# A change to a kernel

A Trainium2 kernel in raw Bass. Each change is traced through the code before it is run; then its result is given, and at the end why.

## The inputs

From the reference program:

~~~python
kernel_name = 'mk_seq_preln_d1_jaxref_r4_332231'
_drawn_inputs = setup_inputs
def setup_inputs(seed: int=0):
    np.random.seed(seed)
    _w = jnp.asarray
    def _L0_attn_setup():
        import jax, jax.numpy as jnp
        import numpy as np
        B, S, QD = (2, 1024, 512)
        H, D = (32, 64)
        INNER = H * D
        key = jax.random.key(seed)
        ks = jax.random.split(key, 6)
        scale = 1.0 / np.sqrt(QD)
        return {'hidden_states': jax.random.normal(ks[0], (B, S, QD), dtype=jnp.float32), 'Wq': jax.random.normal(ks[1], (QD, INNER), dtype=jnp.float32) * scale, 'Wk': jax.random.normal(ks[2], (QD, INNER), dtype=jnp.float32) * scale, 'Wv': jax.random.normal(ks[3], (QD, INNER), dtype=jnp.float32) * scale, 'Wo': jax.random.normal(ks[4], (INNER, QD), dtype=jnp.float32) * (1.0 / np.sqrt(INNER)), 'bo': jax.random.normal(ks[5], (QD,), dtype=jnp.float32) * 0.01}
    _L0_attn_in = _L0_attn_setup()
    def _L0_ffn_setup():
        import jax, jax.numpy as jnp
        import numpy as np
        E, TOP_K, D, H = (8, 2, 512, 352)
        B, S = (2, 512)
        key = jax.random.key(seed)
        ks = jax.random.split(key, 8)
        x = jax.random.normal(ks[0], (B, S, D), dtype=jnp.float32)
        gate_w = jax.random.normal(ks[1], (E, D), dtype=jnp.float32) * (1.0 / np.sqrt(D))
        gate_b = jax.random.normal(ks[2], (E,), dtype=jnp.float32) * 0.01
        bias = jnp.zeros((E,), dtype=jnp.float32)
        w1 = jax.random.normal(ks[3], (E, H, D), dtype=jnp.float32) * (1.0 / np.sqrt(D))
        b1 = jax.random.normal(ks[4], (E, H), dtype=jnp.float32) * 0.01
        w2 = jax.random.normal(ks[5], (E, D, H), dtype=jnp.float32) * (1.0 / np.sqrt(H))
        b2 = jax.random.normal(ks[6], (E, D), dtype=jnp.float32) * 0.01
        return {'x': x, 'gate_w': gate_w, 'gate_b': gate_b, 'bias': bias, 'w1': w1, 'b1': b1, 'w2': w2, 'b2': b2}
    _L0_ffn_in = _L0_ffn_setup()
    _d = {'L0_attn_hidden_states': _L0_attn_in['hidden_states'], 'L0_attn_Wq': _L0_attn_in['Wq'], 'L0_attn_Wk': _L0_attn_in['Wk'], 'L0_attn_Wv': _L0_attn_in['Wv'], 'L0_attn_Wo': _L0_attn_in['Wo'], 'L0_attn_bo': _L0_attn_in['bo'], 'L0_ffn_gate_w': _L0_ffn_in['gate_w'], 'L0_ffn_gate_b': _L0_ffn_in['gate_b'], 'L0_ffn_bias': _L0_ffn_in['bias'], 'L0_ffn_w1': _L0_ffn_in['w1'], 'L0_ffn_b1': _L0_ffn_in['b1'], 'L0_ffn_w2': _L0_ffn_in['w2'], 'L0_ffn_b2': _L0_ffn_in['b2']}
    _x0 = _d['L0_attn_hidden_states']
    _d['L0_attn_hidden_states'] = jax.random.normal(jax.random.fold_in(jax.random.key(seed), 1), (1, 2048, 512), dtype=_x0.dtype)
    del _x0
    return _d
def setup_inputs(seed=0):
    import zlib
    import numpy as np
    out = dict(_drawn_inputs(seed))
    spreads = {'L0_ffn_bias': (0.0, 0.1)}
    factors = {'L0_ffn_b1': 8.0, 'L0_ffn_b2': 8.0}
    for name, (base, spread) in spreads.items():
        noise = np.random.default_rng([zlib.crc32(name.encode()), seed]).standard_normal(out[name].shape)
        drawn = base * np.exp(spread * noise) if base else spread * noise
        out[name] = jnp.asarray(drawn.astype(out[name].dtype))
    for name, factor in factors.items():
        out[name] = (out[name] * factor).astype(out[name].dtype)
    return out
~~~

## The kernel

This version passes the check below. Parts that the changes do not touch are left out, as marked.

~~~python
from contextlib import ExitStack
import concourse.bass as bass
from concourse import mybir
F32 = mybir.dt.float32
F32R = mybir.dt.float32r
# ... lines 6 to 11 stand in the diff
AX_X = mybir.AxisListType.X
ds = bass.ds
P = 128
T = 2048
D = 512
INNER = 2048
HD = 64
NT = T // P
FB = D // P
CW = 512
NC = INNER // CW
# ... lines 23 to 25 left out
E = 8
H = 352
EH = E * H
HB = 3
HR = H - 2 * P
W1T = EH // P
NS = T * 2 // P + E - 1
TW = NS + 1
EROWS = T // P + 1
MROWS = E * EROWS + 1
FAR = 1e30
EPS = 1e-5
KB = 1024
# ... lines 39 to 49 stand in the diff
    xn = sb("xn", NT * D, 64 * KB)
# ... lines 51 to 59 left out
    at = sb("at", FB * CW, 168 * KB)
# ... lines 61 to 81 left out
    x_in = sb("x_in", D, 170 * KB)
# ... lines 83 to 89 stand in the diff
    ident = sb("ident", P, M0)
    ones = sb("ones", P, M0 + 512, F32R)
# ... lines 92 to 115 left out
    slot_token = sb("slot_token", TW, M0 + 7072, I32)
    slot_gate = sb("slot_gate", TW, M0 + 7232)
    tile_expert = sb("tile_expert", TW, M0 + 7392, I32)
# ... lines 119 to 124 stand in the diff
    w2_lo = sb("w2_lo", E * HB * D, 136 * KB, F32R)
# ... lines 126 to 132 stand in the diff
    meta_in = sb("meta_in", 2 * P, M0 + 3072)
    R2 = 196 * KB
    used = [R2]
    def small_sb(name, cols, dt=F32):
        at_ = used[0]
        used[0] += -(-(2 if dt is BF16 else 4) * cols // 32) * 32
        assert used[0] <= R2 + 4 * KB
        return sb(name, cols, at_, dt)
# ... lines 141 to 147 left out
    before = small_sb("before", P, BF16)
# ... lines 149 to 155 left out
    slot_i = [small_sb(f"slot_i{b}", 2, I32) for b in range(2)]
    vals = [small_sb(f"vals{b}", 4) for b in range(2)]
# ... lines 158 to 165 stand in the diff
    add_iota = sb("add_iota", TW, AT_END + 320, I32)
    n_e = small_sb("n_e", E)
    same2 = sb("same2", 2, AT_END + 480)
    add_after = sb("add_after", NS, M0 + 6656, I32)
    add_last = sb("add_last", 1, M0 + 6976, I32)
    far = sb("far", TW, M0 + 6816)
# ... lines 172 to 184 stand in the diff
        def pb(name, n=1):
            return ctx.enter_context(nc.psum_tensor(name, [P, n * 512], F32))
        def sem(name):
            return ctx.enter_context(nc.semaphore(name))
        pA = pb("pA", 4)
        pK = pb("pK", 2)
        pT = pb("pT", 1)
        pX = pb("pX", 1)
# ... lines 193 to 202 left out
        s_wq = [sem(f"s_wq{i}") for i in range(NC)]
# ... lines 204 to 227 left out
        wk_lo_ready = sem("wk_lo_ready")
# ... lines 229 to 251 left out
        q_put = sem("q_put")
# ... lines 253 to 259 left out
        xb_ready = sem("xb_ready")
# ... lines 261 to 267 stand in the diff
        score_put = sem("score_put")
        score_ready = sem("score_ready")
        dump_stored = sem("dump_stored")
# ... lines 271 to 280 left out
        w_put = sem("w_put")
        w_hi_ready = sem("w_hi_ready")
        w_lo_ready = sem("w_lo_ready")
# ... lines 284 to 298 left out
        experts_ready = sem("experts_ready")
        after_ready = sem("after_ready")
        meta_put = sem("meta_put")
        ids_ready = sem("ids_ready")
        far_ready = sem("far_ready")
# ... lines 304 to 312 stand in the diff
        h_ready = sem("h_ready")
        hT_put = sem("hT_put")
        hT_ready = sem("hT_ready")
        hT_hi_ready = sem("hT_hi_ready")
        hT_lo_ready = sem("hT_lo_ready")
# ... lines 318 to 320 left out
        WSTEPS = W1T + E * HB
        w_bank = lambda k: (pK, pK, pA, pA, pA, pA)[k % 6][:, (0, 1, 0, 1, 2, 3)[k % 6] * 512:((0, 1, 0, 1, 2, 3)[k % 6] + 1) * 512]
        PE_STEPS = [*range(4), 11, 15, 19, 22, 25, 31, 37]
        W1_SUBS = sum(k < W1T for k in PE_STEPS)
        DVE_STEPS = [k for k in range(WSTEPS) if k not in PE_STEPS]
# ... lines 326 to 341 left out
        by8 = lambda a: a.rearrange("p (n e) -> p n e", e=E)
        tiles_of, up_to, spare, past = (small[:, i * E:(i + 1) * E] for i in range(4))
        blocks = lambda a: a[:, :].rearrange("p (f n) -> p f n", f=FB)
        gw_bank = (pA[:, 0:512], pA[:, 512:1024], gw_late[:, 2 * D:3 * D])
# ... lines 346 to 356 stand in the diff
                sp.dma_start(wk_in[:, :].rearrange("p (f n) -> p f n", f=FB),
                             Wk[:, c * CW:(c + 1) * CW].rearrange("(f p) n -> p f n", p=P)).then_inc(s_wk, 16)
# ... lines 359 to 368 left out
# ... lines 369 to 377 stand in the diff
            def load_pair(n, b):
                sp.dma_start(wv_in[:, b * D:(b + 1) * D].rearrange("p (f n) -> p f n", f=FB),
                             Wv[:, ds(n * P, P)].rearrange("(f p) n -> p f n", p=P)).then_inc(s_wv[b], 16)
                sp.dma_start(wo_in[:, b * D:(b + 1) * D], Wo[ds(n * P, P), :]).then_inc(s_wv[b], 16)
            load_pair(0, 0)
            load_pair(1, 1)
            sp.wait_ge(wk_lo_ready, NC * FB)
            load_wq(0)
            sp.wait_ge(xnT_ready, NT)
            for g in range(4):
# ... lines 388 to 393 stand in the diff
# ... lines 394 to 416 left out
            sp.dma_start(meta_rows[0:P, :], meta_src[:, :]).then_inc(meta_filled, 16)
# ... lines 418 to 424 stand in the diff
            def next_xnT(t):
                sp.wait_ge(xnT_hi_ready, t + (NC * NT + 2))
                sp.wait_ge(xnT_lo_ready, t + (NC * NT + 2))
                if not isinstance(t, int) or t + 2 < NT:
                    sp.dma_start(xnT_in[:, :], xnT_dram[ds(t + 2, 1)].rearrange("a p n -> (a p) n")).then_inc(s_xnTin, 16)
# ... lines 430 to 435 left out
            def tile_io(t):
                if not (isinstance(t, int) and t == 1):
                    next_xnT(t)
                sp.wait_ge(x2_ready, t)
# ... lines 440 to 447 stand in the diff
            load_w1(0, 4, s_w1a)
# ... lines 449 to 456 left out
            sp.wait_ge(q_put, NC * NT - 3)
            load_w1(6, 10, s_w1b)
            sp.wait_ge(q_put, NC * NT - 2)
# ... lines 460 to 467 stand in the diff
            load_w1(15, 16, s_w1c)
            load_w2(0)
            load_w2(1)
            sp.wait_ge(dots_done, E * (NT - 2))
            load_w1(17, W1T, s_w1c)
            sp.wait_ge(o_put, NC * NT)
            load_w1(16, 17, s_w1c)
            sp.wait_ge(x2_ready, NT)
# ... lines 476 to 498 stand in the diff
            pool.wait_ge(pool_own, 1)
            pool.affine_select(ident[:, :], ident[:, :], pattern=[[-1, P]], base=0, channel_multiplier=1,
# ... lines 501 to 506 left out
            def link(ins):
                linked[0] += 1
# ... lines 509 to 514 stand in the diff
                pool.tensor_tensor(wv_lo[:, b], wv_in[:, b], f(wv_hi[:, b]), ALU.subtract).then_inc(wv_lo_ready, 1)
# ... lines 516 to 524 left out
            pool.memset(zero[:, :], 0.0).then_inc(zero_ready, 1)
# ... lines 526 to 546 left out
            link(pool.affine_select(tri8[:, :].rearrange("p (a b) -> p a b", a=E), tri8[:, :].rearrange("p (a b) -> p a b", a=E),
                                    pattern=[[1, E], [-1, E]], base=0, channel_multiplier=0,
# ... lines 549 to 559 stand in the diff
            def step(r, i, ins):
# ... lines 561 to 577 left out
            def put_slots(r, b):
# ... lines 579 to 581 left out
                step(r, 4, pool.tensor_tensor(pair2(prod), pair2(hot[b]), over2(slot8[b]), ALU.mult))
                step(r, 5, pool.tensor_tensor(pair2(prod)[:, :, 0:4], pair2(prod)[:, :, 0:4], pair2(prod)[:, :, 4:8], ALU.add))
# ... lines 584 to 613 stand in the diff
                if i == NS - 1:
                    last = pool.value_load(add_last[0:1, 0:1], min_val=16, max_val=16 * NS)
                    pool.wait_ge(s_add[i % 2], last)
# ... lines 617 to 625 left out
                rows = y_last[:, :] if i == NS - 1 else y[:, i % 2 * D:(i % 2 + 1) * D]
                pool.indirect_dma_start(out, bass.IndirectOffsetOnAxis(slot_token[:, i:i + 1].bitcast(U32), 0),
                                        rows, None, bounds_check=T - 1, oob_is_err=False,
                                        compute_op=ALU.add).then_inc(s_add[i % 2], 16)
            def put_b2(e):
                pool.tensor_copy(w2_in[e][:, :].rearrange("p (f n) -> p f n", f=FB)[:, :, H:H + 1],
                                 b2T[:, e * FB:(e + 1) * FB].unsqueeze(2)).then_inc(b2_put, 1)
# ... lines 633 to 638 stand in the diff
            def tab(ins):
                tabled[0] += 1
                ins.then_inc(table_step, 1)
                pool.wait_ge(table_step, tabled[0])
            def fold(a, n):
                while n > 1:
                    n //= 2
                    tab(pool.tensor_tensor(a[:, :, 0:n], a[:, :, 0:n], a[:, :, n:2 * n], ALU.add))
            pool.wait_ge(x2_ready, NT)
# ... lines 648 to 654 stand in the diff
# ... lines 655 to 665 left out
            pool.indirect_dma_start(meta_in[:, :], None, meta_rows, bass.IndirectOffsetOnAxis(meta_row[:, :].bitcast(U32), 0)
                                    ).then_inc(s_metain, 16)
# ... lines 668 to 686 stand in the diff
            tab(pool.tensor_scalar(padt[:, 0:NS], padt[:, 0:NS], E - 0.5, None, ALU.is_ge))
            tab(pool.tensor_tensor(same[:, 0:NS - 1], same[:, 0:NS - 1], padt[:, 1:NS], ALU.add))
# ... lines 689 to 691 left out
            tab(pool.tensor_tensor(same2[:, 0:1], same2[:, 1:2], padt[:, NS - 1:NS], ALU.add))
            tab(pool.tensor_scalar(same2[:, 1:2], same2[:, 0:1], 1.0, -16.0, ALU.min, ALU.mult))
# ... lines 694 to 703 stand in the diff
            pool.dma_reset()
        @block.scalar
        def _(act):
            def split_wk(c, b):
# ... lines 708 to 712 left out
                nc.scalar.copy(wk_hi[:, at_:at_ + CW], wk_in[:, b * CW:(b + 1) * CW]).then_inc(wk_hi_ready, 1)
# ... lines 714 to 716 left out
            def put_xnT(t):
                act.wait_ge(xnT_put, t + 1)
                nc.scalar.copy(xnT[:, ds(t * D, D)], pT[:, :]).then_inc(xnT_ready, 1)
# ... lines 720 to 965 left out
# ... lines 966 to 971 stand in the diff
                act.wait_ge(w_sub_put, PE_STEPS.index(k) + 1)
                src, rows, dst = w_step(k, w1_lo, w2_lo, w_bank(k))
                nc.scalar.copy(dst, src).then_inc(w_act_ready, 1)
            act.wait_ge(o_put, NC * NT)
# ... lines 976 to 987 left out
            for k in range(6, WSTEPS - 2):
# ... lines 989 to 1038 stand in the diff
                dve.wait_ge(sqrt_ready, n + 1)
                nc.vector.reciprocal(rs[:, 1:2], rs[:, 0:1]).then_inc(rstd_step, 1)
                dve.wait_ge(rstd_step, 4 * n + 1)
                nc.vector.tensor_scalar(rs[:, 2:3], mv[:, 1:2], EPS, rs[:, 1:2], ALU.add, ALU.mult).then_inc(rstd_step, 1)
                dve.wait_ge(rstd_step, 4 * n + 2)
                nc.vector.tensor_scalar(rs[:, 3:4], rs[:, 2:3], rs[:, 1:2], -0.5, ALU.mult, ALU.mult).then_inc(rstd_step, 1)
                dve.wait_ge(rstd_step, 4 * n + 3)
                nc.vector.tensor_scalar(rs[:, 4:5], rs[:, 3:4], 1.5, rs[:, 1:2], ALU.add, ALU.mult).then_inc(rstd_step, 1)
# ... lines 1047 to 1057 left out
            def normalize1(t):
                newton_rstd(t)
                normalize(xn[:, ds(t * D, D)], xn[:, ds(t * D, D)]).then_inc(xn_ready, 1)
            def lo(dst, src, hi):
                return nc.vector.tensor_tensor(dst, src, f(hi), ALU.subtract)
# ... lines 1063 to 1190 left out
            def dve_qsT(m, b):
                dve.wait_ge(qsT_hi_ready, m + 1)
                s = slice(b * CW, (b + 1) * CW)
                lo(qsT_lo[:, s], pA[:, (2 + b) * 512:(3 + b) * 512], qsT_hi[:, s]).then_inc(qsT_lo_ready, 1)
            def dve_qx(t, b):
                dve.wait_ge(xnT_hi_ready, t + (NC * NT + 1))
                s = slice(b * D, (b + 1) * D)
                lo(xnT_lo[:, s], xnT_in[:, :], xnT_hi[:, s]).then_inc(xnT_lo_ready, 1)
            def residual(t):
# ... lines 1200 to 1203 left out
                o = pA[:, 512:1024] if isinstance(t, int) and t == 1 else pX[:, :]
                nc.vector.tensor_tensor(x2[:, :], o, xb[:, :], ALU.add).then_inc(x2_ready, 1)
# ... lines 1206 to 1224 stand in the diff
                    dve.wait_ge(score_put, 1 if t == 0 else 2)
                    s, dots_of = scores_pe[:, :], pT[:, 0:E]
                else:
                    dve.wait_ge(dots_done, E * t)
# ... lines 1229 to 1240 left out
                nc.vector.tensor_copy(topi[:, ds(t * E, E)], topi8[:, :]).then_inc(top_kept, 1)
# ... lines 1242 to 1351 left out
            def w_lo(k):
                dve.wait_ge(w_hi_ready, k + 1)
                src, rows, dst = w_step(k, w1_lo, w2_lo, w_bank(k))
# ... lines 1355 to 1359 left out
            def tiles_per_expert():
# ... lines 1361 to 1368 left out
                v.tensor_tensor(c8, by8(tri8[:, :]), many(tiles_of, E), ALU.mult).then_inc(tiles_step, 1)
# ... lines 1370 to 1379 left out
            v.tensor_copy(slot_token[:, :], pX[:, 0:TW]).then_inc(ids_ready, 1)
            v.tensor_copy(far[:, :], pX[:, TW:2 * TW]).then_inc(far_ready, 1)
            lo_steps(META_AT, WSTEPS - 2)
            def hT_fill():
                dve.wait_ge(w_put, WSTEPS)
                v.memset(hT[96:128, 2 * P:3 * P], 0.0).then_inc(hT_ones, 1)
                dve.wait_ge(hT_ones, 1)
                v.memset(hT[96:97, 2 * P:3 * P], 1.0).then_inc(hT_ones, 1)
# ... lines 1388 to 1433 stand in the diff
        def _(pe):
            def three(dst, lhs, rhs, start, stop):
                nc.tensor.matmul(dst, lhs[0], rhs[0], start=start, stop=False)
                nc.tensor.matmul(dst, lhs[0], rhs[1], start=False, stop=False)
                return nc.tensor.matmul(dst, lhs[1], rhs[0], start=False, stop=stop)
            def two(pair, at, n):
                return (pair[0][:, at:at + n] if isinstance(at, int) else pair[0][:, ds(at, n)],
                        pair[1][:, at:at + n] if isinstance(at, int) else pair[1][:, ds(at, n)])
            pe.wait_ge(ident_ready, 1)
            def transpose_xn(t, b):
# ... lines 1444 to 1446 left out
                for i in range(FB):
                    last = nc.tensor.transpose(pT[:, i * P:(i + 1) * P], xn[:, t * D + i * P:t * D + (i + 1) * P], ident[:, :])
                last.then_inc(xnT_put, 1)
            def project_k(n, c, b):
# ... lines 1451 to 1453 left out
                for i in range(FB):
                    if isinstance(n, int) and n == 0:
                        pe.wait_ge(wk_lo_ready, i + 1)
                    last = three(pK[:, b * 512:(b + 1) * 512], two((xnT_hi, xnT_lo), b * D + i * P, P),
                                 two((wk_hi, wk_lo), c * (FB * CW) + i * CW, CW), i == 0, i == FB - 1)
                last.then_inc(kproj_done, 1)
            def accumulate_at(n, b, start=False, stop=False):
                pe.wait_ge(xn_lo_ready, n + 1)
                pe.wait_ge(k_lo_ready, n + 1)
                for i in range(FB):
                    last = three(pA[:, i * 512:(i + 1) * 512], two((xn_hi, xn_lo), b * D + i * P, P),
# ... lines 1465 to 1533 left out
            def project_q(m, t, c, b):
# ... lines 1535 to 1543 left out
                for i in range(FB):
                    last = three(pK[:, bank * 512:(bank + 1) * 512], two((xnT_hi, xnT_lo), b * D + i * P, P),
# ... lines 1546 to 1555 left out
            def times_m(m, c, b, o):
# ... lines 1557 to 1559 left out
                for j in range(CB):
                    last = three(o, two((qsT_hi, qsT_lo), b * CW + j * P, P),
# ... lines 1562 to 1573 left out
            def transpose_xn2(t):
                pe.wait_ge(xn2_ready, t + 1)
                for i in range(FB):
                    last = nc.tensor.transpose(pT[:, i * P:(i + 1) * P], xn2[:, i * P:(i + 1) * P], ident[:, :])
# ... lines 1578 to 1695 left out
            def subtract_hi(k):
                pe.wait_ge(w_hi_ready, k + 1)
                raw(k, False)
                dst, rows, hi = w_step(k, w1_hi, w2_hi, w_bank(k))
# ... lines 1700 to 1726 left out
            def meta_transpose():
# ... lines 1728 to 1730 left out
                nc.tensor.transpose(pX[:, TW:2 * TW], m[:, :, 1], ident[0:TW, 0:TW]).then_inc(meta_put, 1)
            for k in range(16, WSTEPS - 2):
                w_transpose(k)
                if k - 2 in PE_STEPS:
# ... lines 1735 to 1762 stand in the diff
                if not (isinstance(i, int) and (i == 0 or i >= NS - 2)):
                    pe.wait_ge(y_ready, i)
                for n in range(HB):
# ... lines 1766 to 1768 left out
                    last = three(y_bank(i), hs, (w2_hi[0:w, ds(at_, D)], w2_lo[0:w, ds(at_, D)]),
                                 n == 0, n == HB - 1)
# ... lines 1771 to 1796 stand in the diff
            pe_y(NS - 3, 0, expert(NS - 3))
            pe_hT(NS - 1)
# ... lines 1799 to 1818 left out
~~~

## The check

Each version is built for the chip and then run in the instruction-level simulator with its race detector on. The run must end, and the outputs must be finite and agree with the reference within bounds. A version can fail by a data race, a semaphore race, a deadlock, NaN or inf, wrong values, a read of memory that it has not written, or a refusal by the build. The simulator fills memory that was never written with NaN and refuses most reads of bytes that still belong to an earlier tile.

## Change 1, to the kernel above

~~~diff
--- before.py
+++ after.py
@@ -6,6 +6,7 @@
 BF16 = mybir.dt.bfloat16
 F16 = mybir.dt.float16
 I32 = mybir.dt.int32
+U16 = mybir.dt.uint16
 U32 = mybir.dt.uint32
 ALU = mybir.AluOpType
 ACT = mybir.ActivationFunctionType
@@ -39,11 +40,11 @@
 BASE = 16512
 def block_kernel(nc, x, Wq, Wk, Wv, Wo, bo, gate_w, gate_b, gbias, w1, b1, w2, b2, out):
     xnT_dram = nc.dram_tensor("xnT_dram", (NT, P, D), F32, kind="Internal").ap()
-    xn2_dram = nc.dram_tensor("xn2_dram", (T + P, D), F32, kind="Internal").ap()
+    xr_dram = nc.dram_tensor("xr_dram", (MROWS * P, 2 * D), U16, kind="Internal").ap()
     meta_dram = nc.dram_tensor("meta_dram", (MROWS * P, 2), F32, kind="Internal").ap()
     meta_rows = meta_dram.rearrange("(r p) v -> r (p v)", p=P)
     def sb(name, cols, at, dt=F32, parts=P):
-        assert at + (2 if dt in (BF16, F16) else 4) * cols <= 229344 - BASE, name
+        assert at + (2 if dt in (BF16, F16, U16) else 4) * cols <= 229344 - BASE, name
         return nc.alloc_sbuf_tensor_at(name, [parts, cols], dt, offset=BASE + at)
     wk_hi = sb("wk_hi", FB * INNER, 0, F32R)
     wk_lo = sb("wk_lo", FB * INNER, 32 * KB, F32R)
@@ -83,7 +84,9 @@
     xb = sb("xb", D, 172 * KB)
     x2 = sb("x2", D, 174 * KB)
     xn2 = sb("xn2", D, 176 * KB)
-    gprod = [sb("gprod0", D, 178 * KB), sb("gprod1", D, 201 * KB)]
+    xp = sb("xp", 2 * D, 178 * KB, U16)
+    xp_last = sb("xp_last", 2 * D, 102 * KB, U16)
+    gprod = sb("gprod", D, 201 * KB)
     gw_b = sb("gw_b", 5 * D, 180 * KB)
     gw_late = sb("gw_late", 3 * D, 190 * KB)
     M0 = 200 * KB
@@ -119,6 +122,7 @@
     b1T = sb("b1T", HB * E, M0 + 7552)
     b2T = sb("b2T", FB * E, M0 + 7712)
     zero = sb("zero", D, 198 * KB)
+    zero16 = sb("zero16", D, 198 * KB + 512, U16)
     w1_hi = sb("w1_hi", FB * EH, 0, F32R)
     w1_lo = sb("w1_lo", FB * EH, 44 * KB, F32R)
     w2_hi = sb("w2_hi", E * HB * D, 88 * KB, F32R)
@@ -126,7 +130,8 @@
     w1_at = [(n * KB) for n in (152, 154, 156, 158, 190, 192, *range(104, 122, 2), 134, 136, 194, 182, 184, 186, 188)]
     w1_in = [sb(f"w1_in{k}", D, w1_at[k]) for k in range(W1T)]
     W2C = H + 1
-    w2_at = [122 * KB, 122 * KB + 5664, 156 * KB + 5664, 156 * KB, 156 * KB + 2 * 5664, 156 * KB + 3 * 5664,
+    W2M = 156 * KB - 128
+    w2_at = [122 * KB, 122 * KB + 5664, W2M + 5664, W2M, W2M + 2 * 5664, W2M + 3 * 5664,
              184 * KB, 184 * KB + 5664]
     w2_in = [sb(f"w2_in{e}", FB * W2C, w2_at[e]) for e in range(E)]
     meta_src = sb("meta_src", 2 * P, M0 + 1024)
@@ -158,8 +163,8 @@
     iota32 = sb("iota32", P, used[0], I32)
     cmp = small_sb("cmp", TW * E)
     small = small_sb("small", 6 * E)
-    meta_row = small_sb("meta_row", 1, I32)
-    AT_END = 195 * KB + 384
+    meta_row = sb("meta_row", 1, M0 + 8000, I32)
+    AT_END = M0 + 4096
     padt = sb("padt", TW, AT_END)
     add_base = sb("add_base", NS, AT_END + 160)
     same = sb("same", NS, AT_END + 320)
@@ -172,13 +177,11 @@
     gate_e = sb("gate_e", TW, M0 + 7840)
     gT_hi = sb("gT_hi", D, 184 * KB, F32R)
     gT_lo = sb("gT_lo", D, 186 * KB, F32R)
-    g1_hi = sb("g1_hi", D, M0 + 1024, F32R)
-    g1_lo = sb("g1_lo", D, M0 + 3072, F32R)
-    h_in = sb("h_in", H, 188 * KB)
-    hT = sb("hT", HB * P, 188 * KB + 1408)
-    hT_hi = [sb("hT_hi0", HB * P, 190 * KB + 896, F32R), sb("hT_hi1", HB * P, M0 + 5120, F32R)]
-    hT_lo = [sb("hT_lo0", HB * P, 192 * KB + 384, F32R), sb("hT_lo1", HB * P, 193 * KB + 896, F32R)]
-    xg = sb("xg", 2 * D, 196 * KB)
+    gx = sb("gx", D, 188 * KB)
+    h_in = sb("h_in", H, 190 * KB)
+    hT_hi = [sb("hT_hi0", HB * P, 190 * KB + 1408, F32R), sb("hT_hi1", HB * P, M0 + 5120, F32R)]
+    hT_lo = [sb("hT_lo0", HB * P, 190 * KB + 2944, F32R), sb("hT_lo1", HB * P, 190 * KB + 4480, F32R)]
+    xgT = [sb(f"xgT{b}", 2 * D, (196 + 2 * b) * KB, U16) for b in range(2)]
     y_last = sb("y_last", D, 198 * KB)
     y = sb("y", 2 * D, M0 + 1024)
     with ExitStack() as ctx:
@@ -261,7 +264,11 @@
         x2_ready = sem("x2_ready")
         x2_stored = sem("x2_stored")
         xn2_ready = sem("xn2_ready")
-        xn2_stored = sem("xn2_stored")
+        xp_ready = sem("xp_ready")
+        s_xr = sem("s_xr")
+        xr_zeroed = sem("xr_zeroed")
+        zero_early = sem("zero_early")
+        s_xr_last = sem("s_xr_last")
         dots_done = sem("dots_done")
         xn2T_put = sem("xn2T_put")
         xn2T_ready = sem("xn2T_ready")
@@ -304,9 +311,10 @@
         tanh_ready = sem("tanh_ready")
         gates_ready = sem("gates_ready")
         hT_ones = sem("hT_ones")
-        s_g = [sem(f"s_g{i}") for i in range(2)]
+        s_xt = [sem(f"s_xt{i}") for i in range(2)]
+        rec_lo = sem("rec_lo")
+        rec_hi = sem("rec_hi")
         s_add = [sem(f"s_add{i}") for i in range(2)]
-        gT_put = sem("gT_put")
         gT_hi_ready = sem("gT_hi_ready")
         gT_lo_ready = sem("gT_lo_ready")
         h_put = sem("h_put")
@@ -346,11 +354,9 @@
         m_bank = lambda n: pA[:, 0:512] if isinstance(n, int) and n >= NP - 4 else pX[:, :]
         halves = lambda a: a[:, :].rearrange("p (a n) -> p a n", a=2)
         y_bank = lambda i: pA[:, (i - (NS - 2)) * 512:(i - (NS - 3)) * 512] if isinstance(i, int) and i >= NS - 2 else pK[:, 512:1024]
-        second = lambda i: isinstance(i, int) and i == 1
-        h_bank = lambda i: pA[:, 1024:1024 + H] if second(i) else pK[:, 0:H]
-        g_bank = lambda i: pA[:, 1536:2048] if second(i) else pT[:, :]
-        hT_bank = lambda i: pA[:, 0:512] if second(i) else pX[:, :]
-        g_of = lambda i: (g1_hi, g1_lo) if second(i) else (gT_hi, gT_lo)
+        hT = pT[:, 0:HB * P]
+        planes = lambda a: a[:, :].rearrange("p (h n) -> p h n", h=2)
+        words = lambda a: a[:, :].bitcast(U16).rearrange("p (n h) -> p h n", h=2)
         @block.sync
         def _(sp):
             def load_wk(c):
@@ -369,9 +375,21 @@
             sp.dma_start(bo_b[:, :], bo.partition_broadcast(P)).then_inc(s_small, 16)
             sp.dma_start(gb_b[:, :], gate_b.partition_broadcast(P)).then_inc(s_small, 16)
             sp.dma_start(gb2_b[:, :], gbias.partition_broadcast(P)).then_inc(s_small, 16)
-            for c in range(1, NC):
-                sp.wait_ge(wk_lo_ready, c * FB)
-                load_wk(c)
+            def zero_rows(first, last):
+                for e in range(first, last):
+                    sp.dma_start(xr_dram[e * EROWS * P:(e + 1) * EROWS * P, :].rearrange("(p r) (h n) -> p (r h) n", p=P, h=2),
+                                 zero16[:, :].unsqueeze(1).to_broadcast([P, 2 * EROWS, D])).then_inc(xr_zeroed, 16)
+            sp.wait_ge(wk_lo_ready, FB)
+            load_wk(1)
+            sp.wait_ge(zero_early, 1)
+            zero_rows(0, 3)
+            sp.wait_ge(wk_lo_ready, 2 * FB)
+            load_wk(2)
+            zero_rows(3, 6)
+            sp.dma_start(xr_dram[E * EROWS * P:MROWS * P, :].rearrange("p (h n) -> p h n", h=2),
+                         zero16[:, :].unsqueeze(1).to_broadcast([P, 2, D])).then_inc(xr_zeroed, 16)
+            sp.wait_ge(wk_lo_ready, 3 * FB)
+            load_wk(3)
             def load_wq(c):
                 sp.dma_start(wk_in[:, :].rearrange("p (f n) -> p f n", f=FB),
                              Wq[:, c * CW:(c + 1) * CW].rearrange("(f p) n -> p f n", p=P)).then_inc(s_wq[c], 16)
@@ -388,6 +406,8 @@
                 sp.dma_start(xnT_dram[4 * g:4 * g + 4].rearrange("t p n -> p t n"),
                              xnT[:, 4 * g * D:4 * (g + 1) * D].rearrange("p (t n) -> p t n", t=4)
                              ).then_inc(xnT_stored, 16)
+            zero_rows(6, E)
+            sp.wait_ge(xr_zeroed, 16 * (E + 1))
             with sp.Fori(1, NP // 2 - 2) as h:
                 for b in range(2):
                     sp.wait_ge(m_put, 2 * h + (b - 1))
@@ -418,7 +438,6 @@
             sp.dma_start(meta_rows[P:MROWS, :], meta_src[0:MROWS - P, :]).then_inc(meta_filled, 16)
             sp.wait_ge(zero_ready, 1)
             sp.dma_start(out[T:T + P, :], zero[:, :]).then_inc(dump_stored, 16)
-            sp.dma_start(xn2_dram[T:T + P, :], zero[:, :]).then_inc(dump_stored, 16)
             def load_w1(first, last, s_w1):
                 for k in range(first, last):
                     sp.dma_start(w1_in[k][:, :], w1_rows[k * P:(k + 1) * P, :]).then_inc(s_w1, 16)
@@ -440,8 +459,6 @@
                 sp.dma_start(out[ds((t - 1) * P, P), :], x2[:, :]).then_inc(x2_stored, 16)
                 sp.wait_ge(xb_ready, t + 1)
                 sp.dma_start(x_in[:, :], x[ds((t + 1) * P, P), :]).then_inc(s_xin, 16)
-                sp.wait_ge(xn2_ready, t)
-                sp.dma_start(xn2_dram[ds((t - 1) * P, P), :], xn2[:, :]).then_inc(xn2_stored, 16)
             tile_io(1)
             tile_io(2)
             sp.wait_ge(wq_lo_ready, 2 * NC)
@@ -460,8 +477,6 @@
             load_w1(10, 14, s_w1b)
             sp.wait_ge(x2_ready, NT - 1)
             sp.dma_start(out[(NT - 2) * P:(NT - 1) * P, :], x2[:, :]).then_inc(x2_stored, 16)
-            sp.wait_ge(xn2_ready, NT - 1)
-            sp.dma_start(xn2_dram[(NT - 2) * P:(NT - 1) * P, :], xn2[:, :]).then_inc(xn2_stored, 16)
             sp.wait_ge(q_put, NC * NT - 1)
             load_w1(14, 15, s_w1b)
             sp.wait_ge(q_put, NC * NT)
@@ -476,23 +491,33 @@
             load_w2(2)
             load_w2(4)
             sp.dma_start(out[(NT - 1) * P:NT * P, :], x2[:, :]).then_inc(x2_stored, 16)
-            sp.wait_ge(xn2_ready, NT)
-            sp.dma_start(xn2_dram[(NT - 1) * P:NT * P, :], xn2[:, :]).then_inc(xn2_stored, 16)
             sp.wait_ge(w_sub_put, 4)
             load_w2(3)
             sp.wait_ge(xn2T_put, 2)
             sp.wait_ge(x2_stored, 16 * NT)
-            sp.wait_ge(xn2_stored, 16 * NT)
+            sp.wait_ge(xp_ready, NT)
+            sp.wait_ge(s_xr, 32 * (NT - 1))
             load_w2(5)
             sp.wait_ge(w_put, W1T)
             sp.wait_ge(w_sub_put, W1_SUBS)
             sp.wait_ge(s_metain, 16)
             for e in range(6, E):
                 load_w2(e)
+            def load_tile(i):
+                if i >= 2:
+                    sp.wait_ge(rec_lo, i - 1)
+                    sp.wait_ge(rec_hi, i - 1)
+                row = sp.value_load(meta_row[i:i + 1, 0:1], min_val=0, max_val=MROWS - 1)
+                sp.dma_start_transpose(xgT[i % 2][:, :].rearrange("p (c n) -> p c n", n=P),
+                                       xr_dram[ds(row * P, P), :]).then_inc(s_xt[i % 2], 16)
+            sp.wait_ge(experts_ready, 1)
+            sp.wait_ge(s_xr_last, 32)
+            for i in range(NS):
+                load_tile(i)
             sp.wait_ge(s_add[0], 16 * (NS // 2 + 1))
             sp.wait_ge(s_add[1], 16 * (NS // 2))
             sp.wait_ge(x2_stored, 16 * NT)
-            sp.wait_ge(dump_stored, 32)
+            sp.wait_ge(dump_stored, 16)
         @block.gpsimd
         def _(pool):
             pool.memset(ident[:, :], 1.0).then_inc(pool_own, 1)
@@ -509,6 +534,7 @@
                 ins.then_inc(pool_link, 1)
                 pool.wait_ge(pool_link, linked[0])
             pool.memset(kacc[:, :], 0.0).then_inc(consts_ready, 1)
+            pool.memset(zero16[:, :].bitcast(F32), 0.0).then_inc(zero_early, 1)
             def pool_operands(n):
                 b = slice(n % 2 * D, (n % 2 + 1) * D)
                 pool.wait_ge(operands_hi, n + 1)
@@ -549,11 +575,12 @@
                                     compare_op=ALU.is_ge, fill=0.0))
             link(pool.memset(cum[0][:, :], 0.0))
             link(pool.memset(ones_b[:, :], 1.0))
-            pool.wait_ge(dump_stored, 32)
+            pool.wait_ge(dump_stored, 16)
             pool.affine_select(before[:, :], ones_b[:, :], pattern=[[1, P]], base=0, channel_multiplier=-1,
                                compare_op=ALU.is_gt, fill=0.0).then_inc(r_consts, 1)
             pool.wait_ge(r_consts, 1)
             pool.wait_ge(meta_filled, 32)
+            pool.wait_ge(xr_zeroed, 16 * (E + 1))
             STEPS = 8
             pair2 = lambda a: a[:, :].rearrange("p (c e) -> p c e", c=2)
             over2 = lambda a: a[:, :].unsqueeze(1).to_broadcast([P, 2, E])
@@ -584,30 +611,42 @@
                 step(r, 6, pool.tensor_tensor(pair2(prod)[:, :, 0:2], pair2(prod)[:, :, 0:2], pair2(prod)[:, :, 2:4], ALU.add))
                 step(r, 7, pool.tensor_tensor(pair2(prod)[:, :, 0:1], pair2(prod)[:, :, 0:1], pair2(prod)[:, :, 1:2], ALU.add))
                 step(r, 8, pool.tensor_copy(slot_i[b][:, :].unsqueeze(2), pair2(prod)[:, :, 0:1]))
+                rows = xp_last if isinstance(r, int) and r == NT - 1 else xp
+                pool.wait_ge(xp_ready, r + 1)
+                pool.nop(nofuse=True)
+                for c in range(2):
+                    pool.indirect_dma_start(xr_dram, bass.IndirectOffsetOnAxis(slot_i[b][:, c:c + 1].bitcast(U32), 0),
+                                            rows[:, :], None).then_inc(s_xr_last if rows is xp_last else s_xr, 16)
                 for c in range(2):
                     pool.indirect_dma_start(meta_dram, bass.IndirectOffsetOnAxis(slot_i[b][:, c:c + 1].bitcast(U32), 0),
                                             vals[b][:, 2 * c:2 * c + 2], None).then_inc(s_meta[b], 16)
+            def put_planes(t):
+                last = isinstance(t, int) and t == NT - 1
+                pool.wait_ge(xn2_ready, t + 1)
+                if not (isinstance(t, int) and t == 0 or last):
+                    pool.wait_ge(s_xr, 32 * t)
+                if last:
+                    pool.wait_ge(q_put, NC * NT)
+                pool.nop(nofuse=True)
+                pool.tensor_copy(planes(xp_last if last else xp), words(xn2)).then_inc(xp_ready, 1)
             put_xb(1)
             put_xb(2)
+            put_planes(0)
             put_mask(0, 0, None)
             put_slots(0, 0)
             put_xb(3)
+            put_planes(1)
             put_mask(1, 1, None)
             put_slots(1, 1)
             with pool.Fori(2, NT // 2) as h:
                 for b in range(2):
+                    put_planes(2 * h + (b - 2))
                     put_mask(2 * h + (b - 2), b, 32 * h - 32)
                     put_xb(2 * h + b)
                     put_slots(2 * h + (b - 2), b)
+            put_planes(NT - 2)
             put_mask(NT - 2, 0, 32 * (NT // 2 - 1))
             put_slots(NT - 2, 0)
-            def gather(i):
-                if i == 0:
-                    pool.wait_ge(ids_ready, 1)
-                if i >= 2:
-                    pool.wait_ge(gT_put, i - 1)
-                pool.indirect_dma_start(xg[:, i % 2 * D:(i % 2 + 1) * D], None, xn2_dram,
-                                        bass.IndirectOffsetOnAxis(slot_token[:, i:i + 1].bitcast(U32), 0)).then_inc(s_g[i % 2], 16)
             def add_out(i):
                 if i >= 3:
                     other = pool.value_load(add_after[0:1, i - 1:i], min_val=16, max_val=16 * NS)
@@ -633,6 +672,7 @@
             pool.wait_ge(q_put, NC * NT)
             put_b2(0)
             put_b2(1)
+            put_planes(NT - 1)
             put_mask(NT - 1, 1, 32 * (NT // 2 - 1))
             put_slots(NT - 1, 1)
             tabled = [0]
@@ -648,7 +688,6 @@
             pool.wait_ge(qs_ready, NC * NT)
             pool.wait_ge(o_put, NC * NT)
             pool.wait_ge(x2_stored, 16 * NT)
-            pool.wait_ge(xn2_stored, 16 * NT)
             pool.wait_ge(dots_done, E * (NT - 2))
             pool.wait_ge(xn2T_put, 2)
             for e in range(2, 6):
@@ -668,19 +707,15 @@
             tab(pool.tensor_tensor(by8(cmp[:, :]), wide(iota_j[:, :], E), many(up_to, TW), ALU.subtract))
             tab(pool.tensor_scalar(by8(cmp[:, :]), by8(cmp[:, :]), 0.0, None, ALU.is_ge))
             fold(by8(cmp[:, :]), E)
+            tab(pool.tensor_copy(padt[:, :].unsqueeze(2), by8(cmp[:, :])[:, :, 0:1]))
+            pool.tensor_scalar(tile_expert[:, :], padt[:, :], float(E - 1), None, ALU.min).then_inc(experts_ready, 1)
             pool.wait_ge(w_put, W1T)
             pool.wait_ge(w_sub_put, W1_SUBS)
-            tab(pool.tensor_copy(padt[:, :].unsqueeze(2), by8(cmp[:, :])[:, :, 0:1]))
-            pool.tensor_scalar(tile_expert[:, :], padt[:, :], float(E - 1), None, ALU.min).then_inc(experts_ready, 1)
             put_b2(6)
             put_b2(7)
-            gather(0)
-            gather(1)
-            gather(2)
             pool.wait_ge(experts_ready, 1)
             tab(pool.iota(add_iota[:, :], pattern=[[16, TW // 2], [0, 2]], base=16, channel_multiplier=0))
             tab(pool.tensor_copy(add_base[:, :], add_iota[:, 0:NS]))
-            gather(3)
             tab(pool.tensor_tensor(same[:, :], padt[:, 1:TW], padt[:, 0:NS], ALU.subtract))
             tab(pool.tensor_scalar(same[:, :], same[:, :], 0.0, None, ALU.is_equal))
             tab(pool.tensor_tensor(same2[:, 0:1], padt[:, NS - 1:NS], padt[:, NS - 3:NS - 2], ALU.subtract))
@@ -694,10 +729,8 @@
             tab(pool.tensor_scalar(add_last[:, :], same2[:, 1:2], float(16 * (NS // 2)), None, ALU.add))
             pool.tensor_copy(add_after[:, :], same[:, :]).then_inc(after_ready, 1)
             pool.wait_ge(after_ready, 1)
-            gather(4)
+            pool.wait_ge(ids_ready, 1)
             for i in range(NS):
-                if i + 5 < NS:
-                    gather(i + 5)
                 add_out(i)
             pool.wait_ge(s_add[0], 16 * (NS // 2 + 1))
             pool.wait_ge(s_add[1], 16 * (NS // 2))
@@ -966,6 +999,8 @@
             act_qsT(4 * NT - 1, 1)
             def w_hi(k):
                 act.wait_ge(w_put, k + 1)
+                if k == W1T + 2 * HB + 1:
+                    act.wait_ge(s_xr_last, 32)
                 src, rows, dst = w_step(k, w1_hi, w2_hi, w_bank(k))
                 nc.scalar.copy(dst, src).then_inc(w_hi_ready, 1)
             def w_act_lo(k):
@@ -989,50 +1024,56 @@
                 w_hi(k)
                 if k - 2 in PE_STEPS:
                     w_act_lo(k - 2)
+            def act_rec(i, b):
+                act.wait_ge(s_xt[b], 16 * (i // 2) + 16 if isinstance(i, int) else 8 * i + (16 - 8 * b))
+                if isinstance(i, int) and i == 0:
+                    act.wait_ge(w_put, WSTEPS)
+                else:
+                    act.wait_ge(gT_lo_ready, i)
+                nc.scalar.copy(words(gx)[:, 0, :], planes(xgT[b])[:, 0, :]).then_inc(rec_lo, 1)
             def act_gT(i):
-                act.wait_ge(gT_put, i + 1)
-                if not (isinstance(i, int) and i < 2):
+                act.wait_ge(rec_hi, i + 1)
+                act.wait_ge(rec_lo, i + 1)
+                if not (isinstance(i, int) and i == 0):
                     act.wait_ge(h_put, i)
-                nc.scalar.copy(g_of(i)[0][:, :], g_bank(i)).then_inc(gT_hi_ready, 1)
+                nc.scalar.copy(gT_hi[:, :], gx[:, :]).then_inc(gT_hi_ready, 1)
             def act_h(i):
                 act.wait_ge(h_put, i + 1)
                 if not (isinstance(i, int) and i == 0):
                     act.wait_ge(hT_put, i)
-                nc.scalar.copy(h_in[:, :], h_bank(i)).then_inc(h_ready, 1)
+                nc.scalar.copy(h_in[:, :], pK[:, 0:H]).then_inc(h_ready, 1)
             def act_silu(i, e):
                 act.wait_ge(hT_put, i + 1)
                 if not (isinstance(i, int) and i == 0):
                     act.wait_ge(hT_lo_ready, i)
                 for b in range(HB):
                     w = min(P, H - b * P)
-                    last = nc.scalar.activation(hT[0:w, b * P:(b + 1) * P], hT_bank(i)[0:w, b * P:(b + 1) * P], ACT.Silu,
+                    last = nc.scalar.activation(hT[0:w, b * P:(b + 1) * P], pX[0:w, b * P:(b + 1) * P], ACT.Silu,
                                                 bias=b1T[0:w, ds(b * E + e, 1)])
                 last.then_inc(hT_ready, 1)
-            def act_tile_e(i, e=None, last=False):
+            def act_tile_e(i, b, e=None, last=False):
+                if not last:
+                    act_rec(i + 1, 1 - b)
                 act_h(i)
                 if not last:
                     act_gT(i + 1)
                 if e is None:
                     e = act.value_load(tile_expert[0:1, ds(i, 1)], min_val=0, max_val=E - 1)
                 act_silu(i, e)
-            act.wait_ge(w_put, W1T + 3 * (E - 1))
-            act_gT(0)
             for k in range(WSTEPS - 2, WSTEPS):
                 w_hi(k)
-            act_gT(1)
+            act_rec(0, 0)
+            act_gT(0)
             act.wait_ge(far_ready, 1)
             nc.scalar.activation(gate_e[:, :], far[:, :], ACT.Tanh, scale=0.5).then_inc(tanh_ready, 1)
             act.wait_ge(experts_ready, 1)
-            first_expert = act.value_load(tile_expert[0:1, 0:1], min_val=0, max_val=E - 1)
             act.wait_ge(hT_ones, 2)
-            act_h(0)
-            act_h(1)
-            act_gT(2)
-            act_silu(0, first_expert)
-            act_silu(1, act.value_load(tile_expert[0:1, 1:2], min_val=0, max_val=E - 1))
-            with act.Fori(2, NS - 1) as i:
-                act_tile_e(i)
-            act_tile_e(NS - 1, last=True)
+            for i in range(2):
+                act_tile_e(i, i, act.value_load(tile_expert[0:1, i:i + 1], min_val=0, max_val=E - 1))
+            with act.Fori(1, NS // 2) as h:
+                for b in range(2):
+                    act_tile_e(2 * h + b, b)
+            act_tile_e(NS - 1, 0, last=True)
         @block.vector
         def _(dve):
             def newton_rstd(n):
@@ -1206,19 +1247,19 @@
             def layernorm2(t):
                 newton_rstd(NT + t)
                 if not (isinstance(t, int) and t == 0):
-                    dve.wait_ge(xn2_stored, 16 * t)
+                    dve.wait_ge(xp_ready, t)
                     dve.wait_ge(xn2T_put, 1)
                 normalize(xn2[:, :], x2[:, :]).then_inc(xn2_ready, 1)
             def dots(t, first, last):
                 dve.wait_ge(xn2_ready, t + 1)
                 for e in range(first, last):
                     w = gw_b[:, e * D:(e + 1) * D] if e < 5 else gw_bank[e - 5]
-                    if isinstance(t, int) and t == 1 and e < 2:
+                    if isinstance(t, int) and t == 1 and e < 1:
                         dve.wait_ge(xn2T_ready, 1)
                         dve.wait_ge(score_put, 1)
                     else:
-                        dve.wait_ge(dots_done, E * t + (e - 1 - E))
-                    nc.vector.scalar_tensor_tensor(out=gprod[e % 2][:, :], in0=xn2[:, :], scalar=1.0, in1=w, op0=ALU.mult,
+                        dve.wait_ge(dots_done, E * t + (e - E))
+                    nc.vector.scalar_tensor_tensor(out=gprod[:, :], in0=xn2[:, :], scalar=1.0, in1=w, op0=ALU.mult,
                                                    op1=ALU.mult, accum_out=scores[:, e:e + 1]).then_inc(dots_done, 1)
             def put_scores(t):
                 if isinstance(t, int) and t in (0, NT - 1):
@@ -1388,46 +1429,57 @@
             def put_gates():
                 dve.wait_ge(tanh_ready, 1)
                 v.tensor_scalar(slot_gate[:, :], gate_e[:, :], -0.5, 0.5, ALU.mult, ALU.add).then_inc(gates_ready, 1)
+            def dve_rec(i, b):
+                dve.wait_ge(s_xt[b], 16 * (i // 2) + 16 if isinstance(i, int) else 8 * i + (16 - 8 * b))
+                if isinstance(i, int) and i == 0:
+                    dve.wait_ge(w_put, WSTEPS)
+                else:
+                    dve.wait_ge(gT_lo_ready, i)
+                v.tensor_copy(words(gx)[:, 1, :], planes(xgT[b])[:, 1, :]).then_inc(rec_hi, 1)
             def dve_gT(i):
                 dve.wait_ge(gT_hi_ready, i + 1)
-                lo(g_of(i)[1][:, :], g_bank(i), g_of(i)[0][:, :]).then_inc(gT_lo_ready, 1)
+                lo(gT_lo[:, :], gx[:, :], gT_hi[:, :]).then_inc(gT_lo_ready, 1)
             def dve_hT(i, b):
                 dve.wait_ge(hT_ready, i + 1)
                 if not (isinstance(i, int) and i < 2):
                     dve.wait_ge(y_put, i - 1)
-                v.tensor_copy(hT_hi[b][:, :], hT[:, :]).then_inc(hT_hi_ready, 1)
+                v.tensor_copy(hT_hi[b][:, :], hT).then_inc(hT_hi_ready, 1)
                 dve.wait_ge(hT_hi_ready, i + 1)
-                lo(hT_lo[b][:, :], hT[:, :], hT_hi[b][:, :]).then_inc(hT_lo_ready, 1)
+                lo(hT_lo[b][:, :], hT, hT_hi[b][:, :]).then_inc(hT_lo_ready, 1)
             def dve_y(i, b, added):
                 dve.wait_ge(y_put, i + 1)
                 if not (isinstance(i, int) and i < 2):
                     dve.wait_ge(s_add[b], added)
                 v.tensor_scalar(y[:, b * D:(b + 1) * D], y_bank(i), slot_gate[:, ds(i, 1)], None,
                                 ALU.mult).then_inc(y_ready, 1)
-            dve_gT(0)
+            dve_rec(0, 0)
             for k in range(WSTEPS - 2, WSTEPS):
                 w_lo(k)
+            dve_gT(0)
             hT_fill()
+            put_gates()
+            dve_rec(1, 1)
             dve_gT(1)
-            put_gates()
+            dve_hT(0, 0)
+            dve_rec(2, 0)
             dve_gT(2)
-            dve_hT(0, 0)
             dve_hT(1, 1)
             dve.wait_ge(gates_ready, 1)
             dve.wait_ge(after_ready, 1)
             for i in range(2, 4):
+                dve_rec(i + 1, 1 - i % 2)
                 dve_gT(i + 1)
                 dve_y(i - 2, i % 2, 0)
                 dve_hT(i, i % 2)
             with dve.Fori(2, NS // 2) as h:
                 for b in range(2):
+                    dve_rec(2 * h + (b + 1), 1 - b)
                     dve_gT(2 * h + (b + 1))
                     dve_y(2 * h + (b - 2), b, 16 * h - 16)
                     dve_hT(2 * h + b, b)
             dve_y(NS - 3, 0, 16 * (NS // 2) - 16)
             dve_hT(NS - 1, 0)
             dve_y(NS - 2, 1, 16 * (NS // 2) - 16)
-            dve.wait_ge(gT_put, NS - 1)
             dve.wait_ge(y_put, NS)
             v.tensor_scalar(y_last[:, :], y_bank(NS - 1), slot_gate[:, NS - 1:NS], None, ALU.mult).then_inc(y_ready, 1)
         @block.tensor
@@ -1735,28 +1787,21 @@
                     subtract_hi(k - 2)
                 if k == 35:
                     meta_transpose()
-            def pe_gT(i, b):
-                pe.wait_ge(s_g[b], 16 * (i // 2) + 16 if isinstance(i, int) else 8 * i + (16 - 8 * b))
-                if not (isinstance(i, int) and i < 2):
-                    pe.wait_ge(gT_lo_ready, i)
-                for n in range(FB):
-                    last = nc.tensor.transpose(g_bank(i)[:, n * P:(n + 1) * P], xg[:, b * D + n * P:b * D + (n + 1) * P], ident[:, :])
-                last.then_inc(gT_put, 1)
             def pe_h(i, e):
                 pe.wait_ge(gT_lo_ready, i + 1)
-                if not (isinstance(i, int) and i < 2):
+                if not (isinstance(i, int) and i < 1):
                     pe.wait_ge(h_ready, i)
                 for n in range(FB):
-                    last = three(h_bank(i), two(g_of(i), n * P, P), two((w1_hi, w1_lo), e * H + n * EH, H),
+                    last = three(pK[:, 0:H], two((gT_hi, gT_lo), n * P, P), two((w1_hi, w1_lo), e * H + n * EH, H),
                                  n == 0, n == FB - 1)
                 last.then_inc(h_put, 1)
             def pe_hT(i):
                 pe.wait_ge(h_ready, i + 1)
-                if not (isinstance(i, int) and i < 2):
+                if not (isinstance(i, int) and i < 1):
                     pe.wait_ge(hT_ready, i)
                 for n in range(HB):
                     w = min(P, H - n * P)
-                    last = nc.tensor.transpose(hT_bank(i)[0:w, n * P:(n + 1) * P], h_in[:, n * P:n * P + w], ident[:, :])
+                    last = nc.tensor.transpose(pX[0:w, n * P:(n + 1) * P], h_in[:, n * P:n * P + w], ident[:, :])
                 last.then_inc(hT_put, 1)
             def pe_y(i, b, e):
                 pe.wait_ge(hT_lo_ready, i + 1)
@@ -1771,26 +1816,21 @@
                 last.then_inc(y_put, 1)
             def expert(i):
                 return pe.value_load(tile_expert[0:1, ds(i, 1)], min_val=0, max_val=E - 1)
-            pe_gT(0, 0)
             for k in range(WSTEPS - 2, WSTEPS):
                 w_transpose(k)
             pe.wait_ge(experts_ready, 1)
             first_expert = expert(0)
-            pe.wait_ge(w_lo_ready, DVE_STEPS.index(41) + 1)
-            pe_gT(1, 1)
             pe.wait_ge(w_lo_ready, len(DVE_STEPS) - 2)
             pe.wait_ge(w_act_ready, len(PE_STEPS))
             pe_h(0, first_expert)
+            pe_hT(0)
             pe_h(1, expert(1))
-            pe_hT(0)
-            pe_gT(2, 0)
             pe.wait_ge(w_lo_ready, len(DVE_STEPS))
             pe_hT(1)
             with pe.Fori(1, NS // 2) as h:
                 for b in range(2):
                     i = 2 * h + b
                     pe_h(i, expert(i))
-                    pe_gT(2 * h + (b + 1), 1 - b)
                     pe_y(2 * h + (b - 2), b, expert(2 * h + (b - 2)))
                     pe_hT(i)
             pe_h(NS - 1, expert(NS - 1))
~~~

### Trace

1. The hunks in order.
- `U16`, the `sb` size test and `xr_dram` (137*128 rows of 1024 U16), which replaces `xn2_dram`.
- `xp` at 178 KB, `xp_last` at 102 KB, one `gprod` at 201 KB, `zero16` at 198 KB + 512, and `W2M` = 156 KB - 128.
- `meta_row` to M0+8000 and `AT_END` to M0+4096. `gx`, `h_in`, `hT_hi`, `hT_lo` and `xgT` are laid out anew, and `hT` goes to PSUM `pT`.
- New semaphores; `g_of`, `h_bank` and the second-tile banks go.
- SP: `zero_rows`, `load_tile` by transposing DMA; the `xn2` stores go.
- Pool: `put_planes` and two scatters per tile; gathers go, `experts_ready` comes earlier.
- ACT and DVE: `act_rec`, `dve_rec`, new tile order; `dots` uses one product buffer.
- PE: `pe_gT` goes, and `pe_h`/`pe_hT` use fixed banks.

2. Space. `meta_row` ends at 204800+8004 = 212804, and the limit is 229344-16512 = 212832, so it fits. `gate_e` spans M0+7840 to 8000, so the two only touch. `AT_END` spans M0+4096 to 4584: `meta_in` ends at M0+4096 and `hT_hi1` starts at M0+5120. It lies inside `y` (M0+1024 to 5120), but `dve_y(0)` follows `dve.wait_ge(after_ready, 1)`, and `same`/`padt` are dead by `add_after`. Earlier tenants of M0+4096 stand in left-out lines.

3. Does `W2M` collide? `w2_in` holds 5648 bytes. `w2_in[3]` starts at 159616, inside the last 128 bytes of `w1_in[1]` (154 to 156 KB). `sp.wait_ge(w_sub_put, 4)` precedes `load_w2(3)`, and the first four PE_STEPS are 0 to 3, so step 1's second read is over. `w2_in[5]` runs from 176608 to 182256, below `xp` at 182272. It covers `xn2`, and `sp.wait_ge(xp_ready, NT)` orders that read.

4. `xp_last` covers 102 to 104 KB, which is byte offset 14 KB in `w2_hi`, block 7 of 2 KB, step W1T+7 = 29. The new wait `if k == W1T + 2 * HB + 1` is on 22+6+1 = 29, so ACT waits for both final scatters. Could ACT wait for ever? Pool reaches `put_slots(NT - 1, 1)` after `put_b2(1)`, before any wait on step 29. The rank work of tile 15 on PE and DVE is left out; only its place relative to step 29 stays unproved. The write itself waits on `q_put, NC * NT`; the load schedule frees 134 KB at that same value, which fits weight chunks ending there.

5. Zero fill. DMAs: 3+3+1+2 = 9, and `16 * (E + 1)` = 144 is the full count. Each expert's 17*128 rows become [128, 34, 512], matching the broadcast of `zero16`. Pool scatters only after `pool.wait_ge(xr_zeroed, 16 * (E + 1))`. The later memset of `zero` overlaps `zero16`. Pool's later operand steps need pairs loaded after SP waited for 144, which orders it if the memset follows those steps; the exact place is in left-out lines. Who owns 198.5 KB before `zero_early` is also left out.

6. Planes. `put_planes(0)` waits `xn2_ready` 1; trip t waits `s_xr` 32*t, the two 16-count scatters of every earlier tile, so `xp` is free. At t = 14 that is 448; tile 15 uses `xp_last`. SP waits 32*15 = 480, exactly tiles 0 to 14. `slot_i[b]` is rewritten at r+2, after planes(r+1) has waited 32*(r+1), which covers scatter r. `layernorm2(t)` waits `xp_ready` t before overwriting `xn2`. Is there a cycle? ln2(2) needs planes(1), which follows `put_xb(3)` and scatter 0. Residual 2 precedes ln2(2); the DVE and PE order of routing tile 0 is left out.

7. Values. The U16 halves are integers up to 65535, and the Trainium skill's pages on VectorE and ScalarE give both engines FP32 internal compute, which holds these exactly; the Pool copy is the same dtype on both sides. `planes(xp)` puts low halves in columns 0 to 511 and high halves after. The transpose gives out[p, c, n] = row n, column c*128+p. With c = 4h+f, plane h holds feature f*128+p of token n at f*128+n, which is the layout `two((gT_hi, gT_lo), n * P, P)` reads. A slot index names the same row in `meta_dram` and `xr_dram`, so `row * P` is the matching block.

8. Is the transposing DMA legal? The Trainium skill's DMA page requires HWDGE, a 2-byte dtype, an SBUF destination, partitions in multiples of 16 and 32-byte alignment. SP issues it, U16, 128 rows, and BASE+196 KB is a multiple of 32. All transposes are on the one SP stream, so the two-stream corruption warning does not apply.

9. `load_tile(i)`: i = 0, 1 go at once. i = 2 waits `rec_lo`, `rec_hi` ≥ 1; i = 38 waits 37, so tile 36 has been read. Only one DMA per `s_xt` is in flight: tile 0 needs 16, tile 2 needs 32, and the dynamic form at i = 5, b = 1 gives 40+8 = 48 = 16*2+16. `meta_row` precedes `experts_ready`. The scratch under `xgT` that shows in the diff was last read by the fold and `padt` copy, before `experts_ready`. `y_last` overlaps `xgT[1]`, whose last tile is 37; `dve.wait_ge(y_put, NS)` comes after its use.

10. `gx` sharing. ACT writes low halves and DVE high halves, disjoint bytes. Both wait `gT_lo_ready` i, which follows both reads of tile i-1. `act_gT` waits both rec counts and `h_put` i; `dve_gT` follows through `gT_hi_ready`. The first writes wait `w_put, WSTEPS`, so PE has finished `w2_in[6]` and `w2_in[7]` beneath them; the last PE re-read is step 37, expert 5.

11. Deadlock over the first tiles. DVE rec(0) waits for 46 transposes, and PE issues steps 44 and 45 on banks 2 and 3 of the cycle, freed by earlier `lo` steps. ACT gT(0), DVE gT(0), PE h(0), ACT rec(1), DVE rec(1), ACT h(0), ACT gT(1), PE hT(0), silu(0): each wait is met by an earlier item. Tile 2: DVE gT(3) needs ACT after h(2), which needs PE h(2) with `gT_lo_ready` 3, already posted; then y(0) and hT(2) run. The end: ACT tile 37 does rec(38), DVE's h = 18, b = 1 does rec(38) and gT(38), and PE does h(38). Counts agree.

12. PSUM. `hT` in `pT` is written by ACT and DVE in fp32. `hT_ones` 2 orders the fill before silu, `hT_ready` orders silu before the copy, and `hT_lo_ready` i orders the reads before the next silu. `pX` is overwritten by `pe_hT(0)` after `h_ready` 1, which ACT posts after `far_ready`. `pK` bank 0 and `y_bank` bank 1 are separate.

13. `dots`: at t = 1, e = 1 waits for 1, e = 7 for 7; at t = 2, e = 0 waits for 8. One `gprod` is therefore serialized. `dump_stored` now has one DMA and all waits say 16.

14. The riskiest new access is the pair of half-word writes into `gx`, closed by `gT_lo_ready` before and `rec_lo`/`rec_hi` after. No printed line yields a fault. What remains possible is an early tenant of `zero16`, `xp` or M0+4096, or the hidden routing order against the new waits. The forecast is a pass.

Verdict before the run: it passes the check (chance of passing: 70 in 100).

### Result

The version passed the check.

## Why change 1 passed

A near version read memory that it had not written, or went out of bounds:

~~~text
RuntimeError: Attempt to read data for DRAM tensor xr_dram accessed memory that's partially uninitialized
~~~

From that version to this one:

~~~diff
--- before.py
+++ after.py
@@ -123,4 +123,5 @@
     b2T = sb("b2T", FB * E, M0 + 7712)
     zero = sb("zero", D, 198 * KB)
+    zero16 = sb("zero16", D, 198 * KB + 512, U16)
     w1_hi = sb("w1_hi", FB * EH, 0, F32R)
     w1_lo = sb("w1_lo", FB * EH, 44 * KB, F32R)
@@ -266,4 +267,6 @@
         xp_ready = sem("xp_ready")
         s_xr = sem("s_xr")
+        xr_zeroed = sem("xr_zeroed")
+        zero_early = sem("zero_early")
         s_xr_last = sem("s_xr_last")
         dots_done = sem("dots_done")
@@ -373,7 +376,19 @@
             sp.dma_start(gb_b[:, :], gate_b.partition_broadcast(P)).then_inc(s_small, 16)
             sp.dma_start(gb2_b[:, :], gbias.partition_broadcast(P)).then_inc(s_small, 16)
-            for c in range(1, NC):
-                sp.wait_ge(wk_lo_ready, c * FB)
-                load_wk(c)
+            def zero_rows(first, last):
+                for e in range(first, last):
+                    sp.dma_start(xr_dram[e * EROWS * P:(e + 1) * EROWS * P, :].rearrange("(p r) (h n) -> p (r h) n", p=P, h=2),
+                                 zero16[:, :].unsqueeze(1).to_broadcast([P, 2 * EROWS, D])).then_inc(xr_zeroed, 16)
+            sp.wait_ge(wk_lo_ready, FB)
+            load_wk(1)
+            sp.wait_ge(zero_early, 1)
+            zero_rows(0, 3)
+            sp.wait_ge(wk_lo_ready, 2 * FB)
+            load_wk(2)
+            zero_rows(3, 6)
+            sp.dma_start(xr_dram[E * EROWS * P:MROWS * P, :].rearrange("p (h n) -> p h n", h=2),
+                         zero16[:, :].unsqueeze(1).to_broadcast([P, 2, D])).then_inc(xr_zeroed, 16)
+            sp.wait_ge(wk_lo_ready, 3 * FB)
+            load_wk(3)
             def load_wq(c):
                 sp.dma_start(wk_in[:, :].rearrange("p (f n) -> p f n", f=FB),
@@ -392,4 +407,6 @@
                              xnT[:, 4 * g * D:4 * (g + 1) * D].rearrange("p (t n) -> p t n", t=4)
                              ).then_inc(xnT_stored, 16)
+            zero_rows(6, E)
+            sp.wait_ge(xr_zeroed, 16 * (E + 1))
             with sp.Fori(1, NP // 2 - 2) as h:
                 for b in range(2):
@@ -518,4 +535,5 @@
                 pool.wait_ge(pool_link, linked[0])
             pool.memset(kacc[:, :], 0.0).then_inc(consts_ready, 1)
+            pool.memset(zero16[:, :].bitcast(F32), 0.0).then_inc(zero_early, 1)
             def pool_operands(n):
                 b = slice(n % 2 * D, (n % 2 + 1) * D)
@@ -563,4 +581,5 @@
             pool.wait_ge(r_consts, 1)
             pool.wait_ge(meta_filled, 32)
+            pool.wait_ge(xr_zeroed, 16 * (E + 1))
             STEPS = 8
             pair2 = lambda a: a[:, :].rearrange("p (c e) -> p c e", c=2)
~~~

The riskiest point is that `xr_dram` is read in whole blocks but scattered row by row. `load_tile` transposes 128 rows at `row * P`. T = 2048 tokens with two slots each write 4096 rows, while NS = 39 tiles read 39*128 = 4992 row positions, so, unless a scattered block is read twice (the lines that compute `meta_row` are left out), at least 896 of those reads fall on rows no scatter wrote. The old path met padding by gathering by token, with `xn2_dram[T:T + P, :]` zeroed.

Here `zero_rows` fills all eight regions of 17*128 rows, and one more DMA fills the spare block: nine DMAs, 144. The source is set by `pool.memset(zero16[:, :].bitcast(F32), 0.0)` and SP waits on `zero_early`. Pool's `pool.wait_ge(xr_zeroed, 16 * (E + 1))` stands before any scatter, so no zero lands over a real row. `load_tile` follows `s_xr_last`, which Pool reaches after that wait.

The near version lacks exactly these lines. Its run ends with a read of `xr_dram` that "accessed memory that's partially uninitialized"; likely the transposing read, as the printed code reads `xr_dram` nowhere else. The rule is the checker's, shown by the message: each byte a DMA reads from a U16 `Internal` DRAM scratch like `xr_dram` must have been written. What unwritten padding does on a chip was not run.

The trace in hindsight. The forecast was right. Step 5 decided it: nine DMAs, 144, and the Pool wait before the scatters. It checked the order of the fill without saying why it is needed: padding rows inside a tile that no scatter writes. Step 14 ranked the half-word writes into `gx` above that read, though their two waits do close them. Step 4 (routing of tile 15 against step 29, and the fit of the chunks "ending there"), step 5 (earlier owner of 198.5 KB, place of the `zero` memset), step 2 (M0+4096) and step 6 (routing of tile 0) rested on left-out lines; the pass settles these doubts for the simulator only.

To carry over. When a gather by token becomes a block read of a DRAM scratch filled by scatters, count rows read against rows scattered, and find the fill for the padding and a full-count wait that puts it before the first scatter.
